# A change to a kernel

A Trainium2 kernel in raw Bass. Each change is traced through the code before it is run; then its result is given, and at the end why.

## The inputs

From the reference program:

~~~python
kernel_name = 'mk_decoder_preln_d2_seqx_r8_e7a213'
~~~

The reference program's inputs, by name, type and shape:

~~~text
x: float32 [2, 512, 128]
ctx_1024: float32 [2, 77, 128]
mask_BxSxS2_bk1: bool [2, 512, 77]
mask_Bx1x1xS2_if1: int32 [2, 1, 1, 77]
L0_attn_W_in: float32 [384, 128]
L0_attn_W_out: float32 [128, 128]
L0_attn_W_g1: float32 [128, 128]
L0_attn_W_g2: float32 [128, 128]
L0_attn_ln_w: float32 [128]
L0_xattn_Wq: float32 [128, 128]
L0_xattn_bq: float32 [128]
L0_xattn_Wk: float32 [128, 128]
L0_xattn_bk: float32 [128]
L0_xattn_Wv: float32 [128, 128]
L0_xattn_bv: float32 [128]
L0_xattn_Wo: float32 [128, 128]
L0_xattn_bo: float32 [128]
L0_ffn_Wr: float32 [128, 8]
L0_ffn_br: float32 [8]
L0_ffn_W1: float32 [8, 128, 256]
L0_ffn_W3: float32 [8, 128, 256]
L0_ffn_W2: float32 [8, 256, 128]
L1_attn_Wq: float32 [128, 128]
L1_attn_bq: float32 [128]
L1_attn_Wk: float32 [128, 128]
L1_attn_bk: float32 [128]
L1_attn_Wv: float32 [128, 128]
L1_attn_bv: float32 [128]
L1_xattn_Wq: float32 [128, 128]
L1_xattn_bq: float32 [128]
L1_xattn_Wk: float32 [128, 128]
L1_xattn_bk: float32 [128]
L1_xattn_Wv: float32 [128, 128]
L1_xattn_bv: float32 [128]
L1_xattn_Wo: float32 [128, 128]
L1_xattn_bo: float32 [128]
L1_ffn_Wr: float32 [128, 8]
L1_ffn_W1: float32 [8, 128, 512]
L1_ffn_b1: float32 [8, 512]
L1_ffn_W2: float32 [8, 512, 128]
L1_ffn_b2: float32 [8, 128]
~~~

## The kernel

This version passes the check below. Parts that the changes do not touch are left out, as marked.

~~~python
from collections import namedtuple
from contextlib import ExitStack
import numpy as np
import concourse.bass as bass
from concourse import mybir
ALU = mybir.AluOpType
ACT = mybir.ActivationFunctionType
AX = mybir.AxisListType
F32 = mybir.dt.float32
F32R = mybir.dt.float32r
BF16 = mybir.dt.bfloat16
U32 = mybir.dt.uint32
I32 = mybir.dt.int32
U8 = mybir.dt.uint8
B, S, D = 2, 512, 128
P = 128
TPB = S // P
NT = B * TPB
# ... lines 19 to 27 left out
NPAIR = NT // 2
E0, I0 = 8, 256
C0 = I0 // P
E1, I1 = 8, 512
C1 = I1 // P
CAP = int(S / E1 * 1.25)
# ... lines 34 to 40 stand in the diff
XSCALE = float(HD) ** -0.5
ASCALE = float(D) ** -0.5
LN_X, LN_GLA, LN_X0, LN_F0, LN_ATT, LN_X1, LN_F1 = range(7)
LN_AT = {kb: n for n, kb in enumerate([
# ... lines 45 to 48 left out
UNITS = [(b, e) for b in range(B) for e in range(E0)]
LEVEL_BANK = ((5, 6), (7, 4))
VREP_AT = (((3, 0), (3, 2 * P), (1, 0)), ((0, 0), (0, 2 * P), (3, 0)))
# ... lines 52 to 58 stand in the diff
        out[name] = (at, n)
# ... lines 60 to 76 left out
def program(nc, x, early, glamask, work, half, padmask, keymask, keyrows, ffn0, ffn1, out):
    ctx = ExitStack()
    with ctx:
        def sb(name, shape, dt=F32):
            return ctx.enter_context(nc.sbuf_tensor(name, shape, dt))
        X = sb("X", [P, NT, D])
        N = sb("N", [P, NT, D])
        nT = sb("nT", [P, NT * P])
# ... lines 85 to 88 left out
        moments2 = sb("moments", [P, 2, TPB, 2])
        logvar2 = sb("logvar", [P, 2, TPB])
        rstd2 = sb("rstd", [P, 2, TPB])
        tiny = sb("tiny", [P, 1])
        blank = sb("blank", [P, 512], BF16)
        def wk(name, lo=0, n=None):
            at, size = WORK[name]
            return work_sb[:, at + lo:at + (size if n is None else lo + n)]
# ... lines 97 to 102 left out
        def arena(name, cols):
            offset = -(-nc.sbuf_base // 32) * 32
# ... lines 105 to 109 left out
        ndp, nyt = B * NY * S, B * SLOTS
        dpT = region_a[:, 0:ndp].rearrange("p (b k t) -> p b k t", b=B, k=NY)
        yT = region_a[:, ndp:ndp + nyt].rearrange("p (b n) -> p b n", b=B)
# ... lines 113 to 123 stand in the diff
        probs = region_c[:, nkb:nkb + npr].rearrange("p (i n) -> p i n", i=2)
# ... lines 125 to 132 stand in the diff
        keyrows_sb = sb("keyrows_sb", [P, B, NJ], I32)
# ... lines 134 to 137 left out
        qT = sb("qT", [P, B, S])
# ... lines 139 to 147 left out
        two = sb("two", [P, 3, NT])
        sel = sb("sel", [P, 2, NT, E0])
        coef = sb("coef", [P, NT, E0])
        selh = sb("selh", [P, NT, E1], BF16)
        slot = sb("slot", [P, NT, E1])
        late = 8 * NT * P
        gact = region_a[:, late:late + 2 * S].rearrange("p (i t) -> p i t", i=2)
        hid = region_a[:, late + 2 * S:late + 2 * S + 2 * C0 * S].rearrange("p (i c t) -> p i c t", i=2, c=C0)
# ... lines 156 to 167 left out
        xd = region_d[:, 0:nx].rearrange("p (e b c) -> p e b c", e=E1, b=B)
        h1 = region_d[:, nx:nx + nh].rearrange("p (i c n) -> p i c n", i=2, c=C1)
        vrep_sb = region_d[:, 0:B * NJ * 2 * D].rearrange("p (b j n) -> p b j n", b=B, j=NJ)
        banks = ctx.enter_context(nc.psum_tensor("banks", [P, 8, 512], F32))
        bank = [banks[:, i, :] for i in range(8)]
# ... lines 173 to 177 left out
        kT_mm kT_ready vrep vr_kept vb_ready kblk_ready blank setup maskrow rowm maskT bo_mm bo_ready
# ... lines 179 to 187 stand in the diff
        tile = lambda t, j: t[:, j * P:(j + 1) * P]
        seq = lambda t, b: t[:, b * S:(b + 1) * S]
        ident = ea("ident")
# ... lines 191 to 197 left out
        def _(sp):
            sp.dma_start(X[:, 0:TPB, :], x[0].rearrange("(j p) d -> p j d", p=P)).then_inc(s.x_in0, 16)
            sp.dma_start(early_sb[:, :], early).then_inc(s.early_in, 16)
            sp.dma_start(X[:, TPB:NT, :], x[1].rearrange("(j p) d -> p j d", p=P)).then_inc(s.x_in1, 16)
            sp.dma_start(glam[:, 0:GLA_MASK_N], glamask).then_inc(s.glam_in, 16)
# ... lines 203 to 209 stand in the diff
                sp.dma_start(out[b].rearrange("(j p) d -> p j d", p=P),
                             X[:, b * TPB:(b + 1) * TPB, :]).then_inc(s.out_done, 16)
            sp.wait_ge(s.out_done, 16 * B)
        @block.gpsimd
        def _(pool):
# ... lines 215 to 240 left out
            def values(l, b):
# ... lines 242 to 244 left out
                pool.tensor_tensor(
                    vblk[0:ROWS, l, b, :, :].rearrange("p j (g f) -> p j g f", g=NG),
                    vrep_sb[0:ROWS, b, :, l * D:(l + 1) * D].rearrange("p j (g f) -> p j g f", g=NG),
                    m.broadcast_to([ROWS, NJ, NG, GF]), ALU.mult).then_inc(s.vb_ready, 1)
            for l in range(2):
# ... lines 250 to 253 left out
                for b in range(B):
# ... lines 255 to 261 stand in the diff
            def attention(b):
                pool.wait_ge(s.a_max, b + 1)
# ... lines 264 to 292 stand in the diff
                    ALU.mult).then_inc(s.wdisp, 1)
        @block.scalar
        def _(act):
            def ln_rstd(k, b):
                i = LN_AT[k, b]
# ... lines 298 to 311 stand in the diff
            ln_rstd(LN_X, 0)
            ln_out(LN_X, 0)
            ln_rstd(LN_X, 1)
            for b in range(B):
                act.wait_ge(s.p_lg, b + 1)
                act.activation(seq(decay, b), bank[1][:, :], ACT.Sigmoid).then_inc(s.f_ready, 1)
                act.activation(seq(ks, b), bank[1][:, :], ACT.Sigmoid, scale=-1.0).then_inc(s.k_ready, 1)
# ... lines 319 to 338 left out
            for b in range(B):
                act.wait_ge(s.khat_T, b + 1)
                act.copy(seq(khat, b)[:, 0:3 * P], bank[2 * b][:, 0:3 * P]).then_inc(s.khat_ready, 1)
# ... lines 342 to 350 stand in the diff
                    act.wait_ge(s.score, TPB * (b + 1))
                act.activation(qT[:, b, :], bank[7 if b else 5][:, :], ACT.Identity, bias=wk(f"bq{l}")).then_inc(s.xq_ready, 1)
            def turned_probs(l, i, j):
                g = l * NT + i
                buf, t, r = g // 2 % 2, g % 2, JROWS[j]
                if t == 0 and j == 0 and g // 2 >= 2:
                    act.wait_ge(s.pv, g // 2 - 1)
# ... lines 358 to 360 left out
            def inverse(n):
                act.wait_ge(s.pv, n + 1)
# ... lines 363 to 367 left out
            def attention(b, part):
                if part == 0:
                    act.wait_ge(s.a_qk, 2 * b + 1)
                    act.activation(seq(aqT, b), bank[A_BANK[b][0]][:, :], ACT.Identity, bias=wk("abq")).then_inc(s.a_q, 1)
                elif part == 1:
                    act.wait_ge(s.a_qk, 2 * b + 2)
                    act.activation(seq(akT, b), bank[A_BANK[b][1]][:, :], ACT.Identity, bias=wk("abk")).then_inc(s.a_k, 1)
                elif part < 5:
                    k = part - 2
                    act.wait_ge(s.a_score, 3 * b + k + 1)
                    act.copy(expo[:, b, k, 0:A_COLS[k]], bank[A_BANK[b][3 + k]][:, 0:A_COLS[k]]).then_inc(s.a_raw, 1)
                else:
                    act.wait_ge(s.a_gmax, b + 1)
                    act.mul(nmax[:, b:b + 1], gmax[:, b:b + 1], -ASCALE).then_inc(s.a_nmax, 1)
                    act.wait_ge(s.a_nmax, b + 1)
                    for k, n in enumerate(A_COLS):
                        act.activation(expo[:, b, k, 0:n], expo[:, b, k, 0:n], ACT.Exp, bias=nmax[:, b:b + 1],
                                       scale=ASCALE, accum_out=asum[:, b, k:k + 1]).then_inc(s.a_exp, 1)
            def router_exp(b):
# ... lines 387 to 392 stand in the diff
                        if i == 2:
                            ln_out(LN_X0, 1)
# ... lines 395 to 414 left out
                    if i < NT:
                        g = l * NT + i
# ... lines 417 to 422 stand in the diff
                            ln_rstd(LN_X0, 1)
# ... lines 424 to 427 left out
                    if l == 1:
                        if i == 7:
                            ln_rstd(LN_F1, 0)
                        if i == 0:
                            for part in range(2, 5):
                                attention(1, part)
                        if i == 2:
# ... lines 435 to 469 stand in the diff
                    act.preload_act_table_set("natural_log_exp_and_others")
                    ln_rstd(LN_F0, 1)
                if i == 3:
                    ln_out(LN_F0, 1)
                if i == 5:
# ... lines 475 to 484 stand in the diff
            cross(1)
            def dispatched(b):
                for hf_ in range(2):
                    act.wait_ge(s.xd, 2 * b + hf_ + 1)
# ... lines 489 to 495 stand in the diff
            dispatched(1)
            for it in range(E1):
                for c in (2, 3):
                    act.wait_ge(s.h_mm, 2 * it + 2)
                    if it >= 2 and c == 2:
                        act.wait_ge(s.y_mm, it - 1)
# ... lines 502 to 517 stand in the diff
                dve.wait_ge(s.stats, i + 1)
                for j in range(TPB):
                    last = dve.bn_aggr(moments[:, j, :], stats[:, j, :])
                last.then_inc(s.moments, 1)
            def ln_norm(k, b, src):
                i = LN_AT[k, b]
                moments, rstd = moments2[:, i % 2], rstd2[:, i % 2]
                dve.wait_ge(s.rstd, i + 1)
# ... lines 526 to 534 stand in the diff
            dve.memset(blank[:, :], 0.0).then_inc(s.blank, 1)
# ... lines 536 to 600 left out
            def add_gla(b):
                dve.wait_ge(s.p_out, b + 1)
                xs = X[:, b * TPB:(b + 1) * TPB, :].rearrange("p j d -> p (j d)")
# ... lines 604 to 617 left out
            def router(k, b):
# ... lines 619 to 625 stand in the diff
                else:
                    dve.tensor_copy(logits[:, tb, :], lg).then_inc(s.logit, 1)
                dve.wait_ge(s.logit, n + 1)
# ... lines 629 to 648 left out
            def softmax_two(b):
                tb = slice(b * TPB, (b + 1) * TPB)
                dve.wait_ge(s.ediff, b + 1)
                dve.tensor_scalar(two[:, 2, tb], two[:, 1, tb], 1.0, None, ALU.add).then_inc(s.one, 1)
                dve.wait_ge(s.one, b + 1)
                dve.reciprocal(two[:, 0, tb], two[:, 2, tb]).then_inc(s.w1, 1)
                dve.wait_ge(s.w1, b + 1)
                dve.tensor_tensor(two[:, 2, tb], two[:, 0, tb], two[:, 1, tb], ALU.mult).then_inc(s.w2, 1)
                dve.wait_ge(s.w2, b + 1)
                for r, w in ((0, 0), (1, 2)):
                    last = dve.tensor_tensor(sel[:, r, tb, :], sel[:, r, tb, :],
                                             two[:, w, tb].rearrange("p (j one) -> p j one", one=1).broadcast_to([P, TPB, E0]), ALU.mult)
                last.then_inc(s.coef_p, 1)
                dve.wait_ge(s.coef_p, b + 1)
                dve.tensor_tensor(coef[:, tb, :], sel[:, 0, tb, :], sel[:, 1, tb, :], ALU.add).then_inc(s.coef, 1)
# ... lines 664 to 688 left out
            def attention(b, part):
                if part == 0:
                    dve.wait_ge(s.a_v, b + 1)
                    dve.tensor_tensor(av_sb[:, b * TPB:(b + 1) * TPB, :], bank[A_BANK[b][2]][:, :].rearrange("p (j d) -> p j d", j=TPB),
                                      wk("abv").rearrange("p (one d) -> p one d", one=1).broadcast_to([P, TPB, D]),
                                      ALU.add).then_inc(s.av_ready, 1)
                elif part == 1:
                    for k, n in enumerate(A_COLS):
                        dve.wait_ge(s.a_raw, 3 * b + k + 1)
                        dve.tensor_reduce(amax[:, b, k:k + 1], expo[:, b, k, 0:n], AX.X, ALU.max).then_inc(s.a_pmax, 1)
                    dve.wait_ge(s.a_pmax, 3 * b + 3)
                    dve.tensor_reduce(amax[:, b, 3:4], amax[:, b, 0:3], AX.X, ALU.max).then_inc(s.a_max, 1)
                elif part == 2:
                    dve.wait_ge(s.a_exp, 3 * b + 3)
                    dve.tensor_reduce(asum[:, b, 3:4], asum[:, b, 0:3], AX.X, ALU.add).then_inc(s.a_sum, 1)
                else:
                    dve.wait_ge(s.a_gsum, b + 1)
                    dve.reciprocal(rtot[:, b:b + 1], gsum[:, b:b + 1]).then_inc(s.a_rtot, 1)
                    dve.wait_ge(s.a_rtot, b + 1)
                    dve.wait_ge(s.a_pv, b + 1)
                    xs = X[:, b * TPB:(b + 1) * TPB, :].rearrange("p j d -> p (j d)")
                    dve.scalar_tensor_tensor(out=xs, in0=bank[A_BANK[b][6]][:, :], scalar=rtot[:, b:b + 1], in1=xs,
                                             op0=ALU.mult, op1=ALU.add).then_inc(s.x_att, 1)
# ... lines 712 to 723 left out
            def cross(l):
                for i in range(NT + 2):
# ... lines 726 to 729 left out
                    if i < NT:
# ... lines 731 to 738 left out
                        dve.tensor_tensor(
                            probs[:, g % 2, :].rearrange("p (m h k) -> p m h k", m=NG, h=GH), sc,
                            mx.rearrange("p m (h one) -> p m h one", one=1).broadcast_to([P, NG, GH, KEYS]),
                            ALU.subtract).then_inc(s.probs_ready, 1)
                    if i >= 5 and i % 2:
                        residual(l, (i - 5) // 2)
                    if i == NT + 1:
# ... lines 746 to 751 stand in the diff
                    if l == 0:
# ... lines 753 to 757 left out
                        if i == 7:
                            dve.wait_ge(s.x_res, NPAIR // B)
                            ln_moments(LN_F0, 0, X)
                    else:
# ... lines 762 to 766 left out
                        if i == 2:
                            attention(1, 3)
                            dve.wait_ge(s.x_att, B)
                            ln(LN_X1, 1, X)
                        if i == 7:
# ... lines 772 to 823 stand in the diff
            residual(1, NPAIR - 1)
            dve.wait_ge(s.x_res, 2 * NPAIR)
            ln_moments(LN_F1, 1, X)
# ... lines 827 to 852 left out
            for b in range(B):
                dve.wait_ge(s.comb, b + 1)
                xs = X[:, b * TPB:(b + 1) * TPB, :].rearrange("p j d -> p (j d)")
                dve.tensor_tensor(xs, xs, bank[6 + b][:, :], ALU.add).then_inc(s.final, 1)
        @block.tensor
        def _(pe):
            def mm(o, l, r, start=True, stop=True, **kw):
                return pe.matmul(o, lhsT=l, rhs=r, start=start, stop=stop, **kw)
            def warm(n, o):
                for _ in range(n):
# ... lines 863 to 874 stand in the diff
                pe.wait_ge(s.nT, LN_AT[k, b] + 1)
# ... lines 876 to 970 left out
            for b in range(B):
# ... lines 972 to 974 left out
                for j in range(TPB):
                    last = mm(bank[2 * b][:, j * P:(j + 1) * P], tile(nT, b * TPB + j), ea("wout"))
                last.then_inc(s.p_out, 1)
            def query(l, b):
                turned(LN_X1 if l else LN_X0, b)
                mm(bank[7 if b else 5][:, :], wk(f"wq{l}"), seq(nT, b)).then_inc(s.q_mm, 1)
# ... lines 981 to 987 stand in the diff
                if part == 0:
# ... lines 989 to 1000 stand in the diff
                elif part < 6:
# ... lines 1002 to 1013 stand in the diff
                        mm(ok[:, 0:P], tile(akT, b * TPB + kt), aqT[:, q0:q0 + P], stop=False)
                        last = mm(ok[:, 0:P], hf("ident"), hf("future"), start=False)
                        if n > P:
                            last = mm(ok[:, P:n], tile(akT, b * TPB + kt), aqT[:, q0 + P:q0 + n])
# ... lines 1018 to 1024 stand in the diff
                            c = at + (j - kt) * P
                            last = mm(o[:, j * P:(j + 1) * P], expo[:, b, k, c:c + P], av_sb[:, b * TPB + kt, :],
                                      start=(kt == 0), stop=(kt == j))
                    last.then_inc(s.a_pv, 1)
            def scores(l, i):
                g, b = l * NT + i, i // TPB
                if i % TPB == 0:
                    pe.wait_ge(s.xq_ready, 2 * l + b + 1)
# ... lines 1033 to 1077 left out
            def project(l, p):
                n = l * NPAIR + p
                pe.wait_ge(s.heads_r, n + 1)
                if n:
                    pe.wait_ge(s.x_res, n)
                pe.wait_ge(s.xq_ready, 2 * l + 2)
                pe.wait_ge(s.nT, LN_AT[LN_X1 if l else LN_X0, 1] + 1 + (p >= 2))
                for t in range(2):
                    last = mm(bank[7][:, t * P:(t + 1) * P], headsT[:, t * P:(t + 1) * P], wk(f"wo{l}"))
                last.then_inc(s.wo, 1)
            def cross(l):
                for i in range(NT + 2):
                    if i < NT:
                        scores(l, i)
                    if l == 0:
                        if i == 2:
                            ln(LN_X0, 1)
                    else:
                        if i == 0:
                            warm(4, bank[5])
                            ln(LN_ATT, 1)
                            for part in range(6):
                                attention(1, part)
                        if i == 1:
                            pe.wait_ge(s.a_raw, 3 * B)
# ... lines 1103 to 1144 left out
            pe.wait_ge(s.maskT, 1)
# ... lines 1146 to 1203 stand in the diff
            project(1, NPAIR - 1)
# ... lines 1205 to 1219 stand in the diff
            ln(LN_F1, 1, 2 * NPAIR)
            warm(FILL_ROUTING[1], bank[2])
# ... lines 1222 to 1224 left out
            pe.wait_ge(s.logit, 4)
# ... lines 1226 to 1230 left out
            for it in range(E1 + 2):
                if it < E1:
                    for c in range(C1):
                        if it and c == 0:
                            pe.wait_ge(s.h_dve, it)
                        if it and c == 2:
                            pe.wait_ge(s.h_act, it)
                        last = mm(bank[2 + c // 2][:, (c % 2) * B * CAP:(c % 2 + 1) * B * CAP], ffn1_sb[:, it, 0, c * P:(c + 1) * P],
# ... lines 1239 to 1251 stand in the diff
                        pe.wait_ge(s.y_ready, it - 1)
# ... lines 1253 to 1267 left out
                for k in range(NY):
# ... lines 1269 to 1275 stand in the diff
                            if k == NY - 1:
                                last.then_inc(s.comb, 1)
def constants():
# ... lines 1279 to 1281 left out
    for lv in range(1, LEVELS):
        seg = 1 << (lv - 1)
        key, query = r[:, None] // seg, r[None, :] // seg
# ... lines 1285 to 1290 left out
    both = lambda n, base=0.0: np.broadcast_to(np.arange(n, dtype=np.float32) + np.float32(base), (P, n))
# ... lines 1292 to 1305 left out
    levels, head, rows, both, half = constants()
# ... lines 1307 to 1331 left out
    ffn0 = np.stack([a["L0_ffn_W1"].transpose(1, 0, 2), a["L0_ffn_W3"].transpose(1, 0, 2), chunks(a["L0_ffn_W2"], C0)], 2)
# ... lines 1333 to 1346 left out
~~~

## The check

Each version is built for the chip and then run in the instruction-level simulator with its race detector on. The run must end, and the outputs must be finite and agree with the reference within bounds. A version can fail by a data race, a semaphore race, a deadlock, NaN or inf, wrong values, a read of memory that it has not written, or a refusal by the build. The simulator fills memory that was never written with NaN and refuses most reads of bytes that still belong to an earlier tile.

## Change 1, to the kernel above

~~~diff
--- before.py
+++ after.py
@@ -34,7 +34,7 @@
 SLOTS = E1 * CAP
 NY = SLOTS // P
 YT_AT = [-(-P * (k + 1) // CAP) + 1 for k in range(NY)]
-DPT_AT = [[(n // NY, n % NY) for n in range(B * NY) if n // 2 == it] for it in range(NY)]
+DPT_FROM = 2
 LEVELS = 8
 EPS = 1e-5
 BIG = 1024.0
@@ -52,7 +52,7 @@
 A_TILES = ((0,), (1, 3), (2,))
 A_COLS = (S, S, 2 * P)
 A_PLACE = {0: (0, 0), 1: (1, 0), 3: (1, 3 * P), 2: (2, 0)}
-A_BANK = ((5, 5, 5, 5, 5, 5, 5), (5, 6, 4, 5, 6, 4, 6))
+A_BANK = ((6, 7, 6, 7, 6, 7, 6), (5, 6, 4, 5, 6, 4, 6))
 def columns(*parts):
     at, out = 0, {}
     for name, n in parts:
@@ -113,11 +113,9 @@
         y1 = region_a[:, ndp + nyt:ndp + 2 * nyt].rearrange("p (b k d) -> p b k d", b=B, k=NY)
         region_b, offset_b = arena("region_b", E0 * 3 * I0)
         ffn0_sb = region_b[:, :].rearrange("p (e m i) -> p e m i", e=E0, m=3)
-        disp = nc.alloc_sbuf_tensor_at("disp", [P, NT, E1, CAP], F32R, offset=offset_b)
+        disp = nc.alloc_sbuf_tensor_at("disp", [P, NT, E1, CAP], F32, offset=offset_b)
         region_e, offset_e = arena("region_e", E1 * 2 * I1)
         ffn1_sb = region_e[:, :].rearrange("p (e m i) -> p e m i", e=E1, m=2)
-        whi = nc.alloc_sbuf_tensor_at("whi", [P, E0, 2 * I0], F32R, offset=offset_e)
-        wlo = nc.alloc_sbuf_tensor_at("wlo", [P, E0, 2 * I0], F32R, offset=offset_e + 4 * E0 * 2 * I0)
         nkb, npr, npt = 2 * B * GK, 2 * HK, NJ * NG * 2 * P
         region_c, offset_c = arena("region_c", nkb + npr + npt)
         kblk = region_c[:, 0:nkb].rearrange("p (l b n) -> p l b n", l=2, b=B)
@@ -125,8 +123,8 @@
         ptT = [a.rearrange("p (c t q) -> p c t q", c=NJ * NG, t=2) for a in (region_a[:, 6 * NT * P:6 * NT * P + npt], region_c[:, nkb + npr:])]
         wdisp = region_c[:, 0:NT * E1 * CAP].rearrange("p (j e c) -> p j e c", j=NT, e=E1)
         totals, offset_t = arena("totals", 2 * NT * P)
-        xhi = nc.alloc_sbuf_tensor_at("xhi", [P, B, S], F32R, offset=offset_t)
-        xlo = nc.alloc_sbuf_tensor_at("xlo", [P, B, S], F32R, offset=offset_t + 4 * B * S)
+        boosted = totals[:, 0:2 * S].rearrange("p (i t) -> p i t", i=2)
+        yT0 = totals[:, 2 * S:3 * S]
         vblk = sb("vblk", [P, 2, B, NJ, NG * GF])
         rowm1 = sb("rowm1", [P, B, NJ, GF])
         keep1 = sb("keep1", [P, B, NJ])
@@ -179,9 +177,9 @@
         q_mm xq_ready score rmax probs_ready exp_ready pT pT_ready pv heads_r log_r rsum_r
         wo x_bias x_res
         r_mm logit top topi topf diff ediff one w1 w2 eq1 coef_p coef
-        w_hi w_lo x_hi x_lo gu act hid down x_ffn act_free
+        gu act spread xs hid down y0_kept y0_back x_ffn
         a_q a_k a_qk a_v av_ready a_score a_raw a_pmax a_max a_gmax a_nmax a_exp a_sum a_gsum a_rtot a_pv x_att
-        b_shift b_exp b_sum b_rec b_prob selp selh pos slot n_hi n_lo disp wdisp xd xd_ready dpT dpT_ready
+        b_shift b_exp b_sum b_rec b_prob selp selh pos slot disp wdisp xd xd_ready dpT dpT_ready
         h_mm h_dve h_act y_mm y_ready yt yt_ready comb final""".split()
         s = namedtuple("Signals", names)(*[ctx.enter_context(nc.semaphore(n)) for n in names])
         block = ctx.enter_context(nc.Block())
@@ -203,7 +201,7 @@
             sp.dma_start(work_sb[:, :], work).then_inc(s.work_in, 16)
             sp.wait_ge(s.work_in, 16)
             sp.dma_start(ffn0_sb[:, :, :, :], ffn0.rearrange("p (e m i) -> p e m i", e=E0, m=3)).then_inc(s.ffn0_in, 16)
-            sp.wait_ge(s.gu, C0 * len(UNITS))
+            sp.wait_ge(s.ffn0_in, 16)
             sp.dma_start(ffn1_sb[:, :, :, :], ffn1.rearrange("p (e m i) -> p e m i", e=E1, m=2)).then_inc(s.ffn1_in, 16)
             for b in range(B):
                 sp.wait_ge(s.final, b + 1)
@@ -255,7 +253,7 @@
                     values(l, b)
             def add_bias(l, b):
                 pool.wait_ge(s.bo_ready, 1)
-                pool.wait_ge(s.normed, LN_AT[LN_X1 if l else LN_X0, b] + 1)
+                pool.wait_ge(s.normed, TPB * (LN_AT[LN_X1 if l else LN_X0, b] + 1))
                 xs = X[:, b * TPB:(b + 1) * TPB, :]
                 bo = wk("bo1" if l else "bo0").rearrange("p (one d) -> p one d", one=1).broadcast_to([P, TPB, D])
                 pool.tensor_tensor(xs, xs, bo, ALU.add).then_inc(s.x_bias, 1)
@@ -264,29 +262,15 @@
                 pool.partition_all_reduce(gmax[:, b:b + 1], amax[:, b, 3:4], P, bass.bass_isa.ReduceOp.max).then_inc(s.a_gmax, 1)
                 pool.wait_ge(s.a_sum, b + 1)
                 pool.partition_all_reduce(gsum[:, b:b + 1], asum[:, b, 3:4], P, bass.bass_isa.ReduceOp.add).then_inc(s.a_gsum, 1)
-            pool.dma_start(whi[:, :, :], ffn0.rearrange("p (e m i) -> p e (m i)", e=E0, m=3)[:, :, 0:2 * I0]).then_inc(s.w_hi, 16)
             add_bias(0, 0)
             add_bias(0, 1)
-            pool.wait_ge(s.ffn0_in, 16)
-            pool.wait_ge(s.w_hi, 16)
-            for e in range(E0):
-                pool.tensor_tensor(wlo[:, e, :], ffn0_sb[:, e, 0:2, :].rearrange("p m i -> p (m i)"), whi[:, e, :], ALU.subtract).then_inc(s.w_lo, 1)
-            for b in range(B):
-                pool.wait_ge(s.x_hi, b + 1)
-                pool.wait_ge(s.nT, LN_AT[LN_F0, b] + 1)
-                pool.tensor_tensor(xlo[:, b, :], seq(nT, b), xhi[:, b, :], ALU.subtract).then_inc(s.x_lo, 1)
             attention(0)
             add_bias(1, 0)
             attention(1)
             add_bias(1, 1)
-            for b in range(B):
-                pool.wait_ge(s.n_hi, b + 1)
-                pool.tensor_tensor(xlo[:, b, :], N[:, b * TPB:(b + 1) * TPB, :].rearrange("p j d -> p (j d)"),
-                                   xhi[:, b, :], ALU.subtract).then_inc(s.n_lo, 1)
+            pool.wait_ge(s.disp, NT)
+            pool.wait_ge(s.pv, 2 * NPAIR)
             for j in range(NT):
-                pool.wait_ge(s.disp, j + 1)
-                if j == 0:
-                    pool.wait_ge(s.pv, 2 * NPAIR)
                 pool.tensor_tensor(
                     wdisp[:, j, :, :], disp[:, j, :, :],
                     coef[:, j, :].rearrange("p (e one) -> p e one", one=1).broadcast_to([P, E1, CAP]),
@@ -298,14 +282,12 @@
                 moments, logvar, rstd = moments2[:, i % 2], logvar2[:, i % 2], rstd2[:, i % 2]
                 act.wait_ge(s.moments, i + 1)
                 if i >= 2:
-                    act.wait_ge(s.normed, i - 1)
+                    act.wait_ge(s.normed, TPB * (i - 1))
                 act.activation(logvar[:, :], moments[:, :, 1], ACT.Ln, bias=tiny[:, 0:1]).then_inc(s.logvar, 1)
                 act.wait_ge(s.logvar, i + 1)
                 act.activation(rstd[:, :], logvar[:, :], ACT.Exp, scale=-0.5).then_inc(s.rstd, 1)
             def ln_out(k, b, scale=1.0):
                 act.wait_ge(s.turned, LN_AT[k, b] + 1)
-                if k == LN_F0:
-                    act.copy(xhi[:, b, :], bank[7][:, :]).then_inc(s.x_hi, 1)
                 act.activation(seq(nT, b), bank[7][:, :], ACT.Copy, scale=scale).then_inc(s.nT, 1)
             act.wait_ge(s.setup, 1)
             act.preload_act_table_set("natural_log_exp_and_others")
@@ -342,9 +324,6 @@
             for b in range(B):
                 ln_rstd(LN_GLA, b)
                 ln_out(LN_GLA, b, scale=ea("lnw"))
-            def norm_hi(b):
-                act.wait_ge(s.normed, LN_AT[LN_F1, b] + 1)
-                act.copy(xhi[:, b, :], N[:, b * TPB:(b + 1) * TPB, :].rearrange("p j d -> p (j d)")).then_inc(s.n_hi, 1)
             def query(l, b):
                 act.wait_ge(s.q_mm, 2 * l + b + 1)
                 if l:
@@ -387,6 +366,10 @@
                 cf = coef[:, b * TPB:(b + 1) * TPB, :]
                 act.wait_ge(s.b_shift, b + 1)
                 act.activation(cf, cf, ACT.Exp).then_inc(s.b_exp, 1)
+            def keep_y0(b):
+                act.wait_ge(s.down, E0 * (b + 1))
+                for h in range(2):
+                    act.copy(yT0[:, h * 2 * P:(h + 1) * 2 * P], bank[4][:, h * 2 * P:(h + 1) * 2 * P]).then_inc(s.y0_kept, 1)
             def cross(l):
                 for i in range(NT + 2):
                     if l == 0:
@@ -417,6 +400,9 @@
                         act.wait_ge(s.probs_ready, g + 1)
                         act.activation(probs[:, g % 2, :], probs[:, g % 2, :], ACT.Exp, scale=XSCALE).then_inc(s.exp_ready, 1)
                     if i == NT + 1:
+                        if l == 0:
+                            act.wait_ge(s.diff, 1)
+                            act.activation(two[:, 1, 0:TPB], two[:, 0, 0:TPB], ACT.Exp).then_inc(s.ediff, 1)
                         inverse(l * NPAIR + NPAIR - 1)
                     if l == 0:
                         if i == 0:
@@ -435,35 +421,34 @@
                             ln_rstd(LN_X1, 1)
                         if i == 8:
                             ln_out(LN_F1, 0)
-                            norm_hi(0)
                         if i == 9:
                             router_exp(0)
             ln_rstd(LN_X0, 0)
             ln_out(LN_X0, 0)
             query(0, 0)
             cross(0)
-            act.wait_ge(s.diff, 1)
-            act.activation(two[:, 1, 0:TPB], two[:, 0, 0:TPB], ACT.Exp).then_inc(s.ediff, 1)
             for i in range(len(UNITS)):
                 for u in range(C0 * i, C0 * i + C0):
-                    act.wait_ge(s.gu, u + 1)
+                    act.wait_ge(s.gu, 2 * u + 1)
                     if u >= 2:
                         act.wait_ge(s.hid, u - 1)
                     act.activation(gact[:, u % 2, :], bank[2 * (u % 2)][:, :], ACT.Silu).then_inc(s.act, 1)
-                    if (i, u % C0) == (E0 + 1, 0):
+                    if (i, u % C0) == (E0 + 1, 1):
                         act.preload_act_table_set("natural_log_exp_and_others")
                         ln_rstd(LN_ATT, 0)
                     if (i, u % C0) == (E0 + 2, 0):
+                        ln_out(LN_ATT, 0)
+                    if (i, u % C0) == (E0 + 2, 1):
                         attention(0, 0)
-                    if (i, u % C0) == (E0 + 2, 1):
+                    if (i, u % C0) == (E0 + 3, 0):
                         attention(0, 1)
-                    if (i, u % C0) == (E0 + 3, 0):
+                    if (i, u % C0) == (E0 + 4, 0):
                         attention(0, 2)
-                    if (i, u % C0) == (E0 + 3, 1):
+                    if (i, u % C0) == (E0 + 4, 1):
                         attention(0, 3)
-                    if (i, u % C0) == (E0 + 4, 0):
+                    if (i, u % C0) == (E0 + 5, 0):
                         attention(0, 4)
-                    if (i, u % C0) == (E0 + 5, 0):
+                    if (i, u % C0) == (E0 + 6, 0):
                         act.preload_act_table_set("natural_log_exp_and_others")
                         attention(0, 5)
                 if i == 1:
@@ -475,10 +460,11 @@
                     act.preload_act_table_set("natural_log_exp_and_others")
                     act.wait_ge(s.diff, 2)
                     act.activation(two[:, 1, TPB:NT], two[:, 0, TPB:NT], ACT.Exp).then_inc(s.ediff, 1)
-                if i == E0 + 1:
-                    ln_out(LN_ATT, 0)
+                if i == E0:
+                    keep_y0(0)
             act.preload_act_table_set("natural_log_exp_and_others")
             ln_rstd(LN_X1, 0)
+            keep_y0(1)
             ln_out(LN_X1, 0)
             query(1, 0)
             ln_rstd(LN_ATT, 1)
@@ -489,7 +475,6 @@
                     act.copy(xd[:, 4 * hf_:4 * hf_ + 4, b, :],
                              bank[hf_][:, 0:4 * CAP].rearrange("p (e c) -> p e c", e=4)).then_inc(s.xd_ready, 1)
             ln_rstd(LN_F1, 1)
-            norm_hi(1)
             ln_out(LN_F1, 1)
             router_exp(1)
             dispatched(0)
@@ -502,16 +487,17 @@
                     last = act.activation(h1[:, it % 2, c, :], bank[3][:, (c % 2) * B * CAP:(c % 2 + 1) * B * CAP], ACT.Relu,
                                           bias=wk("b1", it * C1 + c, 1))
                 last.then_inc(s.h_act, 1)
-                for n, (b, k) in enumerate(DPT_AT[it] if it < NY else ()):
-                    act.wait_ge(s.dpT, 2 * it + n + 1)
-                    act.copy(dpT[:, b, k, :], bank[n][:, :]).then_inc(s.dpT_ready, 1)
+                k = it - DPT_FROM
+                for b in range(B if 0 <= k < NY else 0):
+                    act.wait_ge(s.dpT, B * k + b + 1)
+                    act.copy(dpT[:, b, k, :], bank[b][:, :]).then_inc(s.dpT_ready, 1)
         @block.vector
         def _(dve):
             def ln_moments(k, b, src):
                 i = LN_AT[k, b]
                 stats, moments = stats2[:, i % 2], moments2[:, i % 2]
                 if i >= 2:
-                    dve.wait_ge(s.normed, i - 1)
+                    dve.wait_ge(s.normed, TPB * (i - 1))
                 for j in range(TPB):
                     last = dve.bn_stats(stats[:, j, :], src[:, b * TPB + j, :])
                 last.then_inc(s.stats, 1)
@@ -526,9 +512,8 @@
                 if norm_before(k, b):
                     dve.wait_ge(s.turned, norm_before(k, b))
                 for j in range(TPB):
-                    last = dve.tensor_scalar(N[:, b * TPB + j, :], src[:, b * TPB + j, :], moments[:, j, 0:1],
-                                             rstd[:, j:j + 1], ALU.subtract, ALU.mult)
-                last.then_inc(s.normed, 1)
+                    dve.tensor_scalar(N[:, b * TPB + j, :], src[:, b * TPB + j, :], moments[:, j, 0:1],
+                                      rstd[:, j:j + 1], ALU.subtract, ALU.mult).then_inc(s.normed, 1)
             def ln(k, b, src):
                 ln_moments(k, b, src)
                 ln_norm(k, b, src)
@@ -619,7 +604,7 @@
                 n = B * k + b
                 tb = slice(b * TPB, (b + 1) * TPB)
                 dve.wait_ge(s.r_mm, n + 1)
-                lg = bank[5][:, 0:TPB * E0].rearrange("p (j e) -> p j e", j=TPB)
+                lg = bank[6 if n == 1 else 5][:, 0:TPB * E0].rearrange("p (j e) -> p j e", j=TPB)
                 if k == 0:
                     dve.tensor_tensor(logits[:, tb, :], lg, wk("br0").rearrange("p (one e) -> p one e", one=1).broadcast_to([P, TPB, E0]),
                                       ALU.add).then_inc(s.logit, 1)
@@ -746,6 +731,8 @@
                         router(l, 0)
                         if l:
                             chosen(0)
+                        else:
+                            softmax_two(0)
                         heads(l, NPAIR - 1)
                     elif i >= 4 and i % 2 == 0:
                         heads(l, (i - 4) // 2)
@@ -772,52 +759,55 @@
                             dve.wait_ge(s.x_res, NPAIR + NPAIR // B)
                             ln_moments(LN_F1, 0, X)
             cross(0)
-            softmax_two(0)
-            dve.wait_ge(s.coef, 1)
+            def shared(i):
+                b = UNITS[i][0]
+                dve.wait_ge(s.spread, i + 1)
+                dve.wait_ge(s.nT, LN_AT[LN_F0, b] + 1)
+                dve.tensor_tensor(boosted[:, i % 2, :], seq(nT, b), bank[5][:, :], ALU.mult).then_inc(s.xs, 1)
+            def add_ffn0(b):
+                for h in range(2):
+                    dve.wait_ge(s.y0_back, 2 * b + h + 1)
+                    x2 = X[:, b * TPB + 2 * h:b * TPB + 2 * h + 2, :].rearrange("p j d -> p (j d)")
+                    dve.tensor_tensor(x2, x2, bank[6][:, h * 2 * P:(h + 1) * 2 * P], ALU.add).then_inc(s.x_ffn, 1)
             residual(0, NPAIR - 1)
+            shared(0)
             dve.wait_ge(s.x_res, NPAIR)
             ln_moments(LN_F0, 1, X)
-            for i in range(len(UNITS) + 1):
-                if i < len(UNITS):
-                    for c in range(C0):
-                        u = C0 * i + c
-                        dve.wait_ge(s.act, u + 1)
-                        if i >= 2:
-                            dve.wait_ge(s.down, i - 1)
-                        dve.tensor_tensor(hid[:, i % 2, c, :], bank[2 * (u % 2) + 1][:, :], gact[:, u % 2, :], ALU.mult).then_inc(s.hid, 1)
-                        if (i, c) == (E0 + 1, 0):
-                            ln_norm(LN_ATT, 0, X)
-                if i >= 1:
-                    b, e = UNITS[i - 1]
-                    dve.wait_ge(s.down, i)
+            for i in range(len(UNITS)):
+                for c in range(C0):
+                    u = C0 * i + c
+                    dve.wait_ge(s.act, u + 1)
+                    dve.wait_ge(s.gu, 2 * u + 2)
                     if i >= 2:
-                        dve.wait_ge(s.x_ffn, i - 1)
-                    for j in range(TPB):
-                        t = b * TPB + j
-                        last = dve.scalar_tensor_tensor(out=X[:, t, :], in0=bank[4][:, j * P:(j + 1) * P],
-                                                        scalar=coef[:, t, e:e + 1], in1=X[:, t, :], op0=ALU.mult, op1=ALU.add)
-                    last.then_inc(s.x_ffn, 1)
-                if i == 2:
+                        dve.wait_ge(s.down, i - 1)
+                    dve.tensor_tensor(hid[:, i % 2, c, :], bank[2 * (u % 2) + 1][:, :], gact[:, u % 2, :], ALU.mult).then_inc(s.hid, 1)
+                    if c == 0 and i + 1 < len(UNITS):
+                        shared(i + 1)
+                    if (i, c) == (E0 + 2, 0):
+                        ln_norm(LN_ATT, 0, X)
+                if i == 1:
                     ln_norm(LN_F0, 1, X)
-                if i == 4:
+                if i == 3:
                     router(0, 1)
-                if i == 6:
+                if i == 5:
                     softmax_two(1)
-                    dve.wait_ge(s.coef, B)
-                if i == E0:
-                    dve.wait_ge(s.x_ffn, E0)
+                if i == E0 + 1:
+                    add_ffn0(0)
+                    dve.wait_ge(s.x_ffn, 2)
                     ln_moments(LN_ATT, 0, X)
-                if i == E0 + 2:
+                if i == E0 + 3:
                     attention(0, 0)
-                if i == E0 + 4:
+                if i == E0 + 5:
                     attention(0, 1)
-                if i == E0 + 7:
-                    ln_norm(LN_X1, 0, X)
                 if i == E0 + 6:
                     attention(0, 2)
-                    attention(0, 3)
-                    dve.wait_ge(s.x_att, 1)
-                    ln_moments(LN_X1, 0, X)
+            attention(0, 3)
+            dve.wait_ge(s.x_att, 1)
+            ln_moments(LN_X1, 0, X)
+            ln_norm(LN_X1, 0, X)
+            add_ffn0(1)
+            dve.wait_ge(s.x_ffn, 2 * B)
+            ln(LN_ATT, 1, X)
             dve.wait_ge(s.x_ffn, len(UNITS))
             ln(LN_ATT, 1, X)
             cross(1)
@@ -863,12 +853,12 @@
                     mm(o[:, 0:512], hf("ident"), half_sb[:, 0:512].bitcast(BF16))
             def ln(k, b, residuals=0):
                 i = LN_AT[k, b]
-                pe.wait_ge(s.normed, i + 1)
                 if i:
                     pe.wait_ge(s.nT, i)
                 if residuals:
                     pe.wait_ge(s.x_res, residuals)
                 for j in range(TPB):
+                    pe.wait_ge(s.normed, TPB * i + j + 1)
                     last = pe.transpose(bank[7][:, j * P:(j + 1) * P], N[:, b * TPB + j, :], ident)
                 last.then_inc(s.turned, 1)
             def turned(k, b):
@@ -981,7 +971,7 @@
             def router(l, b):
                 turned(LN_F1 if l else LN_F0, b)
                 for j in range(TPB):
-                    last = mm(bank[5][:, j * E0:(j + 1) * E0], tile(nT, b * TPB + j), wk(f"wr{l}"))
+                    last = mm(bank[6 if (l, b) == (0, 1) else 5][:, j * E0:(j + 1) * E0], tile(nT, b * TPB + j), wk(f"wr{l}"))
                 last.then_inc(s.r_mm, 1)
             def attention(b, part):
                 o = bank[A_BANK[b][part]]
@@ -989,12 +979,10 @@
                     turned(LN_ATT, b)
                     mm(o[:, :], wk("aq"), seq(nT, b)).then_inc(s.a_qk, 1)
                 elif part == 1:
-                    if b == 0:
-                        pe.wait_ge(s.a_q, b + 1)
                     mm(o[:, :], wk("ak"), seq(nT, b)).then_inc(s.a_qk, 1)
                 elif part == 2:
                     if b == 0:
-                        pe.wait_ge(s.a_k, b + 1)
+                        pe.wait_ge(s.a_q, b + 1)
                     for j in range(TPB):
                         last = mm(o[:, j * P:(j + 1) * P], tile(nT, b * TPB + j), wk("av"))
                     last.then_inc(s.a_v, 1)
@@ -1002,12 +990,10 @@
                     k = part - 3
                     if k == 0:
                         pe.wait_ge(s.a_k, b + 1)
-                        if b == 0:
-                            pe.wait_ge(s.av_ready, b + 1)
+                    elif k == 2 - (b == 0):
+                        pe.wait_ge(s.av_ready, b + 1)
                     elif b == 0:
-                        pe.wait_ge(s.a_raw, 3 * b + k)
-                    elif k == 2:
-                        pe.wait_ge(s.av_ready, b + 1)
+                        pe.wait_ge(s.a_raw, 1)
                     for kt in A_TILES[k]:
                         at, n, q0 = A_PLACE[kt][1], S - kt * P, b * S + kt * P
                         ok = o[:, at:at + n]
@@ -1018,7 +1004,6 @@
                     last.then_inc(s.a_score, 1)
                 else:
                     pe.wait_ge(s.a_exp, 3 * b + 3)
-                    pe.wait_ge(s.av_ready, b + 1)
                     for j in range(TPB):
                         for kt in range(j + 1):
                             k, at = A_PLACE[kt]
@@ -1146,58 +1131,80 @@
             warm(FILL_GLA[4], bank[4])
             pe.wait_ge(s.vb_ready, 2 * B)
             cross(0)
+            def spread(i):
+                b, e = UNITS[i]
+                pe.wait_ge(s.coef, b + 1)
+                if i:
+                    pe.wait_ge(s.xs, i)
+                for j in range(TPB):
+                    last = mm(bank[5][:, j * P:(j + 1) * P], coef[:, b * TPB + j, e:e + 1].broadcast_to([P, P]), ident)
+                last.then_inc(s.spread, 1)
+            def gate_up(i, c, m):
+                b, e = UNITS[i]
+                u = C0 * i + c
+                if m == 0 and u >= 2:
+                    pe.wait_ge(s.hid, u - 1)
+                if m:
+                    pe.wait_ge(s.xs, i + 1)
+                mm(bank[2 * (u % 2) + m][:, :], ffn0_sb[:, e, m, c * P:(c + 1) * P], boosted[:, i % 2, :] if m else seq(nT, b)).then_inc(s.gu, 1)
+            def down(i):
+                b, e = UNITS[i]
+                pe.wait_ge(s.hid, C0 * (i + 1))
+                if b and e == 0:
+                    pe.wait_ge(s.y0_kept, 2)
+                for c in range(C0):
+                    last = mm(bank[4][:, :], ffn0_sb[:, e, 2, c * P:(c + 1) * P], hid[:, i % 2, c, :],
+                              start=(e == 0 and c == 0), stop=(e == E0 - 1 and c == C0 - 1))
+                last.then_inc(s.down, 1)
+            def back(b):
+                if b:
+                    pe.wait_ge(s.x_att, 1)
+                for h in range(2):
+                    pe.wait_ge(s.y0_kept, 2 * b + h + 1)
+                    for j in range(2 * h, 2 * h + 2):
+                        last = pe.transpose(bank[6][:, j * P:(j + 1) * P], yT0[:, j * P:(j + 1) * P], ident)
+                    last.then_inc(s.y0_back, 1)
             pe.wait_ge(s.ffn0_in, 16)
-            for i in range(len(UNITS) + 1):
-                if i < len(UNITS):
-                    b, e = UNITS[i]
-                    for c in range(C0):
-                        u = C0 * i + c
-                        if u >= 2:
-                            pe.wait_ge(s.hid, u - 1)
-                        if c == 0:
-                            pe.wait_ge(s.x_lo, b + 1)
-                            pe.wait_ge(s.w_lo, e + 1)
-                        for m in range(2):
-                            w = slice(m * I0 + c * P, m * I0 + (c + 1) * P)
-                            o = bank[2 * (u % 2) + m][:, :]
-                            mm(o, whi[:, e, w], xhi[:, b, :], stop=False)
-                            mm(o, whi[:, e, w], xlo[:, b, :], start=False, stop=False)
-                            last = mm(o, wlo[:, e, w], xhi[:, b, :], start=False)
-                        last.then_inc(s.gu, 1)
-                        if (i, c) == (0, 0):
-                            project(0, NPAIR - 1)
-                        if (i, c) == (3, 0):
-                            ln(LN_F0, 1, NPAIR)
-                        if (i, c) == (4, 0):
-                            pe.wait_ge(s.logit, 1)
-                            router(0, 1)
-                        if (i, c) == (E0 + 1, 1):
-                            ln(LN_ATT, 0)
-                            pe.wait_ge(s.logit, 2)
-                        if (i, c) == (E0 + 2, 0):
-                            attention(0, 0)
-                        if (i, c) == (E0 + 2, 1):
-                            attention(0, 1)
-                        if (i, c) == (E0 + 3, 0):
-                            attention(0, 3)
-                        if (i, c) == (E0 + 3, 1):
-                            attention(0, 4)
-                        if (i, c) == (E0 + 4, 0):
-                            attention(0, 5)
-                        if (i, c) == (E0 + 6, 0):
-                            attention(0, 6)
-                if i >= 1:
-                    b, e = UNITS[i - 1]
-                    pe.wait_ge(s.hid, C0 * i)
-                    if i >= 2:
-                        pe.wait_ge(s.x_ffn, i - 1)
-                    for j in range(TPB):
-                        for c in range(C0):
-                            last = mm(bank[4][:, j * P:(j + 1) * P], hid[:, (i - 1) % 2, c, j * P:(j + 1) * P],
-                                      ffn0_sb[:, e, 2, c * P:(c + 1) * P], start=(c == 0), stop=(c == C0 - 1))
-                    last.then_inc(s.down, 1)
-                if i == E0 + 2:
-                    attention(0, 2)
+            spread(0)
+            gate_up(0, 0, 0)
+            project(0, NPAIR - 1)
+            for i in range(len(UNITS)):
+                for c in range(C0):
+                    if i + c:
+                        gate_up(i, c, 0)
+                    gate_up(i, c, 1)
+                    if c == 0 and i + 1 < len(UNITS):
+                        spread(i + 1)
+                    if (i, c) == (2, 1):
+                        ln(LN_F0, 1, NPAIR)
+                    if (i, c) == (3, 1):
+                        router(0, 1)
+                    if (i, c) == (E0 + 1, 0):
+                        back(0)
+                    if (i, c) == (E0 + 2, 0):
+                        ln(LN_ATT, 0)
+                        pe.wait_ge(s.logit, 2)
+                    if (i, c) == (E0 + 2, 1):
+                        attention(0, 0)
+                    if (i, c) == (E0 + 3, 0):
+                        attention(0, 1)
+                    if (i, c) == (E0 + 3, 1):
+                        attention(0, 2)
+                    if (i, c) == (E0 + 4, 0):
+                        attention(0, 3)
+                    if (i, c) == (E0 + 4, 1):
+                        attention(0, 4)
+                    if (i, c) == (E0 + 5, 0):
+                        attention(0, 5)
+                    if (i, c) == (E0 + 7, 0):
+                        attention(0, 6)
+                if i:
+                    down(i - 1)
+            down(len(UNITS) - 1)
+            back(1)
+            ln(LN_X1, 0)
+            query(1, 0)
+            cross(1)
             ln(LN_X1, 0)
             query(1, 0)
             cross(1)
@@ -1205,15 +1212,13 @@
             def dispatch(b):
                 if b:
                     pe.wait_ge(s.xd_ready, 2)
-                pe.wait_ge(s.n_lo, b + 1)
                 for j in range(TPB):
                     t = b * TPB + j
                     pe.wait_ge(s.disp, t + 1)
                     for half_ in range(2):
-                        for part in (xhi, xlo):
-                            last = mm(bank[half_][:, 0:4 * CAP], tile(part[:, b, :], j),
-                                      disp[:, t, 4 * half_:4 * half_ + 4, :].rearrange("p e c -> p (e c)"),
-                                      start=(j == 0 and part is xhi), stop=(j == TPB - 1 and part is xlo))
+                        last = mm(bank[half_][:, 0:4 * CAP], N[:, t, :],
+                                  disp[:, t, 4 * half_:4 * half_ + 4, :].rearrange("p e c -> p (e c)"),
+                                  start=(j == 0), stop=(j == TPB - 1))
                         if j == TPB - 1:
                             last.then_inc(s.xd, 1)
             warm(FILL_ROUTING[0], bank[2])
@@ -1239,13 +1244,14 @@
                                   xd[:, it, :, :].rearrange("p b c -> p (b c)"))
                         if c % 2:
                             last.then_inc(s.h_mm, 1)
-                for n, (b, k) in enumerate(DPT_AT[it] if it < NY else ()):
-                    if it:
-                        pe.wait_ge(s.dpT_ready, 2 * it + n - 1)
+                k = it - DPT_FROM
+                for b in range(B if 0 <= k < NY else 0):
+                    if k:
+                        pe.wait_ge(s.dpT_ready, B * (k - 1) + b + 1)
                     pe.wait_ge(s.wdisp, (b + 1) * TPB)
                     for j in range(TPB):
                         w = wdisp[:, b * TPB + j, :, :].rearrange("p e c -> p (e c)")
-                        last = pe.transpose(bank[n][:, j * P:(j + 1) * P], w[:, k * P:(k + 1) * P], ident)
+                        last = pe.transpose(bank[b][:, j * P:(j + 1) * P], w[:, k * P:(k + 1) * P], ident)
                     last.then_inc(s.dpT, 1)
                 for k in range(NY):
                     if YT_AT[k] == it:
@@ -1269,7 +1275,7 @@
                     if YT_AT[k] == it:
                         pe.wait_ge(s.yt_ready, k + 1)
                         for b in range(B):
-                            pe.wait_ge(s.dpT_ready, b * NY + k + 1)
+                            pe.wait_ge(s.dpT_ready, B * k + b + 1)
                             for j in range(TPB):
                                 last = mm(bank[6 + b][:, j * P:(j + 1) * P], dpT[:, b, k, j * P:(j + 1) * P], y1[:, b, k, :],
                                           start=(k == 0 and j == 0), stop=(k == NY - 1), skip_group_check=True)
~~~

### Trace

1. The hunks, in the diff's order.
- `DPT_AT` becomes `DPT_FROM = 2`. `A_BANK[0]` moves from bank 5 to banks 6 and 7.
- `disp` becomes F32. `whi`, `wlo`, `xhi` and `xlo` go. `boosted` and `yT0` are laid in `totals`.
- Semaphores: `w_*`, `x_hi/lo`, `act_free` and `n_hi/lo` go; `spread xs y0_kept y0_back` come.
- SP: the `ffn1` load waits for `ffn0_in`, not `gu`.
- Pool: the split work goes, the `normed` wait is scaled by `TPB`, and `wdisp` waits for all of `disp`.
- ACT: `keep_y0` is added, attention placements move, and the first `ediff` moves into `cross(0)`.
- DVE: `normed` counts per tile, the FFN combination goes through `shared`/`add_ffn0`, and the tail is rewritten.
- PE: `spread`, `gate_up`, `down` and `back` are added, attention waits change, the tail changes, and dispatch reads `N` directly.
- The `dpT` order changes on ACT and PE.

2. Space. `totals` holds 2·NT·P = 2048 columns. `boosted` takes 0 to 1023 and `yT0` takes 1024 to 1535, so both fit and nothing grows. The two halves of `boosted` follow `i % 2`.

3. `normed` count. `ln_norm` now increments once per j, 4 per LN. `ln_rstd` and `ln_moments` wait for `TPB * (i - 1)`, Pool for `TPB * (LN_AT + 1)`, and PE for `TPB * i + j + 1`. For i = 0 PE asks for 1, 2, 3, 4. DVE is a strict FIFO and the counts agree.

4. First FFN trip. Does `spread(0)` hang on `coef`? It waits for `coef` >= 1. DVE reaches `softmax_two(0)` in `cross(0)` at i = 9, after `router`. ACT there waits `diff` 1 and raises `ediff` before `inverse`, so nothing waits backwards. PE then does `spread(0)`, `gate_up(0,0,0)` (`gu` 1) and `project(0, 3)`. DVE does `residual(0, 3)` and then `shared(0)`, which needs `spread` 1 and raises `xs` 1. `gate_up(0,0,1)` waits `xs` 1 and gives `gu` 2. ACT waited `2*0+1`, DVE `2*0+2`. Closed.

5. Does `spread(i+1)` overwrite bank 5 while DVE reads it? It waits `xs` >= i+1, which is `shared(i)` completed. `boosted[(i+1) % 2]` was last read for unit i-1. `shared(i+1)` follows the `hid` of (i, 0), which needed `gu` 2·(2i)+2, issued after unit i-1's matmuls. TensorE matmuls complete in program order according to the Trainium skill's TensorE page. Closed.

6. Middle, i = 5 to 9. `spread(8)` is issued in trip 7 and waits `coef` 2; DVE runs `softmax_two(1)` after trip 5, and `ediff` 2 comes from ACT's loop. PE issues `down(7)` at the end of trip 8, making `down` 8. ACT at the end of i = 8 runs `keep_y0(0)`, which waits `E0 * 1` = 8. `down(8)` at the end of trip 9 waits `y0_kept` 2 before starting over in bank 4. `back(0)` in (9, 0) waits 1 and 2 and writes bank 6; DVE after trip 9 waits `y0_back` 1 and 2 and raises `x_ffn` to 1 and 2. `dve.wait_ge(s.x_ffn, 2)` is met.

7. Bank 6 and 7 hand-over in `attention(0, ...)`. Part 0 (bank 6) comes after `turned(LN_ATT)`, whose input follows DVE's read in `add_ffn0(0)`. Part 1 (bank 7) follows `nT`. Part 2 (bank 6) waits `a_q`. Part 3 (bank 7) waits `a_k`. Part 4 has k = 1 = 2 - 1 and waits `av_ready` for bank 6. Part 5 (bank 7) waits `a_raw` 1. Part 6 (bank 6) waits `a_exp` 3, after all raw copies. `back(1)` waits `x_att` 1, which is the read of bank 6. Closed on every bank.

8. For b = 1 the banks are (5, 6, 4, 5, 6, 4, 6). Part 3 waits `a_k`, in ACT's order after `a_q`, which covers banks 5 and 6. Part 5 has k = 2 and waits `av_ready` for bank 4. Closed.

9. After the loop DVE runs `attention(0, 3)`, LN_X1 for b = 0, then `add_ffn0(1)`. PE has issued `down(15)` (`down` 16), ACT runs `keep_y0(1)` after `ln_rstd(LN_X1, 0)`, whose moments precede it on DVE, and `back(1)` raises `y0_back` to 4. `add_ffn0(1)` raises `x_ffn` to 3 and 4, and `wait_ge(s.x_ffn, 2 * B)` asks for 4. Met, and `ln(LN_ATT, 1, X)` follows.

10. The lines next to that addition are context and stay: `dve.wait_ge(s.x_ffn, len(UNITS))` and a second `ln(LN_ATT, 1, X)`. `len(UNITS)` is 2·8 = 16. Who raises `x_ffn`? The old source, `last.then_inc(s.x_ffn, 1)` once per unit, is deleted. What remains is `.then_inc(s.x_ffn, 1)` in `add_ffn0`: two halves, called for b = 0 and b = 1, four in all. Could a left-out line supply twelve more? The passing version already counted exactly one per unit, up to 16, in the deleted loop, so unchanged lines are not expected to raise it. The wait for 16 stays at 4.

11. What waits behind it: DVE never enters `cross(1)`, so `probs_ready` for l = 1 never rises; ACT stops at the `probs_ready` wait for g = 8, PE stalls in `cross(1)`, `final` never rises and SP holds at `sp.wait_ge(s.final, b + 1)`. The run cannot end.

12. PE's tail is doubled the same way: the added `ln(LN_X1, 0)`, `query(1, 0)`, `cross(1)` are followed by the same three context lines. ACT's tail has them once. The second copy would disturb counts later, but PE never gets past the first, since it needs DVE's `cross(1)`.

13. Dispatch and `dpT`. `N[:, t, :]` and `disp` are both fp32, so the operands match. For k = 0, b = 0, 1, `dpT` reaches 1 and 2; ACT waits `B*k+b+1`, and the final matmul waits the same formula on `dpT_ready`. Consistent, though unreached.

14. Weighing. Step 10 is certain on every schedule: DVE waits for 16 on a semaphore that gets 4. The doubled PE tail comes later. The bank and count changes before that point closed on their waits in steps 3 to 9, so no earlier failure is seen. The forecast is a hang on `x_ffn`.

Verdict before the run: it deadlocks (chance of passing: 2 in 100).

### Result

The version failed with a data race.

~~~text
PsumBankConflict: PSUM bank conflict (core 0): DVE READ(banks) and the earlier PE WRITE(banks) both use PSUM bank 6, partitions 0-31, and nothing orders them: the earlier instruction is PE instruction #675 and engine DVE is only synchronized with PE instructions through #673.
Prior Instruction I-2637 :  PE Matmult out=[dt.float32@banks_set+3456:[[4096, 128], [1, 128]]] in=[dt.float32@early_sb_set+769:[[897, 128], [1, 128]], dt.float32@totals_set+1408:[[2048, 128], [1, 128]]] start_tensor_calc=True stop_tensor_calc=True is_transpose=True tile_size=(128, 128) tile_position=(0, 0)  update:S[y0_back]++1
Current Instruction I-1328 : DVE TensorTensor wait:S[y0_back]>=3 out=[dt.float32@X_set+512:[[1024, 128], [1, 256]]] in=[dt.float32@X_set+512:[[1024, 128], [1, 256]], dt.float32@banks_set+3072:[[4096, 128], [1, 256]]] op=AluOpType.add  update:S[x_ffn]++1
~~~

## Trying a fix

The DVE add waits for `y0_back` >= 3 and reads banks+3072, the first half of bank 6, for b = 1. That count covers PE only through #673. PE instruction #675 writes banks+3456, block j = 3 of the second half of the same bank, and its `y0_back` increment is the fourth. Other columns do not help, since bank and quadrant are shared. The change's `dve.wait_ge(s.y0_back, 2 * b + h + 1)` set it off; for b = 0 DVE's wait on a later `gu` hides it. DVE must wait for both halves before its first read. Moving a half to bank 7 would meet `ln(LN_X1, 0)` there. Step 10's wait for 16 on `x_ffn`, which gets 4, and step 12's doubled PE tail also need removal.

~~~diff
--- before.py
+++ after.py
@@ -766,6 +766,6 @@
                 dve.tensor_tensor(boosted[:, i % 2, :], seq(nT, b), bank[5][:, :], ALU.mult).then_inc(s.xs, 1)
             def add_ffn0(b):
+                dve.wait_ge(s.y0_back, 2 * b + 2)
                 for h in range(2):
-                    dve.wait_ge(s.y0_back, 2 * b + h + 1)
                     x2 = X[:, b * TPB + 2 * h:b * TPB + 2 * h + 2, :].rearrange("p j d -> p (j d)")
                     dve.tensor_tensor(x2, x2, bank[6][:, h * 2 * P:(h + 1) * 2 * P], ALU.add).then_inc(s.x_ffn, 1)
@@ -808,6 +808,4 @@
             add_ffn0(1)
             dve.wait_ge(s.x_ffn, 2 * B)
-            ln(LN_ATT, 1, X)
-            dve.wait_ge(s.x_ffn, len(UNITS))
             ln(LN_ATT, 1, X)
             cross(1)
@@ -1206,7 +1204,4 @@
             query(1, 0)
             cross(1)
-            ln(LN_X1, 0)
-            query(1, 0)
-            cross(1)
             project(1, NPAIR - 1)
             def dispatch(b):
~~~

Waiting for 2 or 4 orders all four transposes of `back(b)` before either DVE read. Neither `back(0)` nor `back(1)` needs anything from `add_ffn0` of its own batch, so no cycle arises. `x_ffn` then meets its wait for 4, DVE normalises once and PE runs one tail. The risk lies in `cross(1)`, dispatch and the new `dpT` order, which the failed run never reached, and in left-out waits on `normed`. The printed counts there agree. Chance of passing: 83 in 100.

The patched version passed the check.

The run confirms that the patched version passes the check. It does not test the three hunks singly, and the version was not run on a chip. The patch cures the fault: both halves land before DVE reads. For b = 1 it gives up the overlap of the first add with the second half's transposes; for b = 0 the later `gu` wait already ruled that out. "DVE must wait for both halves before its first read" is too strong, since a free bank for one half would also serve. For b = 1, so would a wait in `back` for `x_ffn` >= 3 between the halves. For b = 0 such a wait would hang, since DVE reaches `add_ffn0(0)` only after a `gu` that PE raises later.

## Why change 1 failed

The rule is the Trainium skill's, on its PSUM page: two engines' accesses to one bank on one 32-partition quadrant must be ordered, even at disjoint columns.

Before the change, the FFN result in bank 4 had a single `down` increment after the unit's last matmul, and PE's next unit waited for `x_ffn`, so no signal came between writes of one result.

A chip is at risk too: where the accesses overlap, that page gives `PSUM_COLLISION`, status 1004, and wrong read data.

The trace in hindsight. Step 9 stopped short. Its "`back(1)` raises `y0_back` to 4" is true, but it took the two-half handshake as one event and did not ask what PE still writes when the count is 3. Step 7's "Closed on every bank" checked `back(1)` only against the earlier attention read, not against its own consumer. Step 6 passed `back(0)` without naming the later `gu` wait that protects it. Listing each `y0_back` value against the PE writes still to come in bank 6 would have shown the race.

Step 10's arithmetic stands. The hang was not reached by the first run, since the race comes in `add_ffn0(1)`, ahead of that wait. The patched version removes the wait for 16 with one `ln(LN_ATT, 1, X)`, and PE's doubled tail. Step 14's "no earlier failure is seen" and its forecast of a hang were wrong because the earlier conflict was missed.

To carry over. When one engine signals a PSUM result in parts to another engine, check the consumer's first read against the producer's remaining writes to the same bank, for each call separately; disjoint columns do not separate them.
